# A change to a kernel

A Trainium2 kernel in raw Bass. Each change is traced through the code before it is run; then its result is given, and at the end why.

## The inputs

From the reference program:

~~~python
kernel_name = 'mk_sandwich_d2_jaxref_r8_bb7b89'
~~~

The reference program's inputs, by name, type and shape:

~~~text
L0_attn_hidden_states: float32 [4, 512, 256]
L0_attn_in_proj_w: float32 [4640, 256]
L0_attn_z_bias: float32 [256]
L0_attn_conv_w: float32 [4352, 4]
L0_attn_conv_b: float32 [4352]
L0_attn_D: float32 [32]
L0_attn_out_proj_w: float32 [256, 256]
L0_attn_norm1_w: float32 [256]
L0_attn_norm2_w: float32 [256]
L0_attn_gate_w: float32 [1024, 256]
L0_attn_up_w: float32 [1024, 256]
L0_attn_down_w: float32 [256, 1024]
L0_ffn_w_router: float32 [256, 8]
L0_ffn_w_fc: float32 [8, 256, 256]
L0_ffn_w_proj: float32 [8, 256, 256]
L1_attn_in_proj_w: float32 [512, 256]
L1_attn_gate_proj_w: float32 [512, 256]
L1_attn_out_proj_w: float32 [256, 512]
L1_attn_conv_weight: float32 [512, 4]
L1_attn_conv_bias: float32 [512]
L1_attn_dt_w: float32 [8, 64]
L1_attn_dt_b: float32 [8]
L1_attn_A_log: float32 [8, 64]
L1_attn_B: float32 [8, 64]
L1_attn_C: float32 [8, 64]
L1_attn_D: float32 [8, 64]
L1_ffn_gate: float32 [8, 256]
L1_ffn_expert_bias: float32 [8]
L1_ffn_w1: float32 [8, 128, 256]
L1_ffn_w2: float32 [8, 256, 128]
L1_ffn_w3: float32 [8, 128, 256]
L1_ffn_shared_w1: float32 [128, 256]
L1_ffn_shared_w2: float32 [256, 128]
L1_ffn_shared_w3: float32 [128, 256]
~~~

## The kernel

This version passes the check below. Parts that the changes do not touch are left out, as marked.

~~~python
from contextlib import ExitStack
import numpy as np
import concourse.bass as bass
from concourse import mybir
F32 = mybir.dt.float32
F32R = mybir.dt.float32r
BF16 = mybir.dt.bfloat16
U32 = mybir.dt.uint32
ALU = mybir.AluOpType
ACT = mybir.ActivationFunctionType
P = 128
N_SEQ, SEQ, D = 4, 512, 256
TILES = SEQ // P
KD = D // P
HEADS, STATE, HDIM = 32, 64, 8
PAIRS = HEADS // 2
PW = 2 * HDIM
# ... lines 18 to 23 left out
FF = 1024 // P
EXPERTS = 8
INNER = 512 // P
EPS = 1e-5
MASKED = -1.0e30
CHUNK = 64
CHUNKS = SEQ // CHUNK
# ... lines 31 to 42 stand in the diff
        out[name] = (at, at + width)
        at += width
    return out, at
PARAM_COLS, PARAM_WIDTH = columns(PARAMS)
# ... lines 47 to 56 left out
def mixer0_order():
# ... lines 58 to 60 left out
    for g in range(N_SEQ):
        first = FIRST_PAIR + g * PAIRS
        begin = first - FIRST_PAIR - (2 if g else 0)
        for n, kind in enumerate(("stat", "xn", "norm0", "turn0", "zx", "soft", "sums")):
            pieces.append((begin + n, (kind, g)))
        for m in range(PAIRS):
            u, at = g * PAIRS + m, first + m
            pieces += [(max(at - 2, FIRST_PAIR), ("decay", u)), (max(at - 1, FIRST_PAIR), ("mask", u)),
                       (at, ("proj", u)), (at + 1, ("dots", u)), (at + 2, ("mix", u))]
        for n in range(QUADS):
            quad, at = g * QUADS + n, first + 4 * n
            pieces += [(at, ("quad", quad)), (at + 6, ("intra", quad)), (at + 7, ("inter", quad)),
                       (at + 8, ("comb", quad)), (at + 9, ("move", quad))]
        pieces += [(first + PAIRS + 6, ("gated", g)), (first + PAIRS + 7, ("join", g))]
    return [piece for _, piece in sorted(pieces, key=lambda p: (p[0], within.index(p[1][0])))]
# ... lines 76 to 94 stand in the diff
    with ExitStack() as ctx:
        def sb(name, shape, dt=F32):
            return ctx.enter_context(nc.sbuf_tensor(name, shape, dt))
        def sem(name):
            return ctx.enter_context(nc.semaphore(name))
        MIXER0, LATER = mixer0_order(), later_order()
        ORDER = MIXER0 + LATER
        LAST = N_SEQ - 1
        banks = [ctx.enter_context(nc.psum_tensor(f"bank{i}", [P, 512], F32)) for i in range(4)]
        dots_mem = ctx.enter_context(nc.psum_tensor("dots_mem", [P, 2, 512], F32))
        banks += [dots_mem[:, 0, :], dots_mem[:, 1, :]]
        banks += [ctx.enter_context(nc.psum_tensor(f"bank{i}", [P, 512], F32)) for i in range(6, 8)]
        X = sb("X", [P, N_SEQ * TILES, D])
        XN = sb("XN", [P, N_SEQ * TILES, D])
# ... lines 109 to 114 stand in the diff
        w_gate1 = sb("w_gate1", [P, KD, EXPERTS])
        neg_a = sb("neg_a", [P, INNER])
        junk = sb("junk", [P, D])
        stats = [sb(f"stats{i}", [P, TILES, 12]) for i in range(8)]
        normed0 = sb("normed", [P, TILES, D])
        to_add = [sb(f"to_add{i}", [P, D]) for i in range(2)]
        hT0 = [sb(f"hT{i}", [P, KD, SEQ])[:, :, :] for i in range(2)]
        rowB = [sb(f"rowB{i}", [P, SEQ]) for i in range(2)]
        smalls = [sb(f"smalls{i}", [P, 5, TILES, HEADS]) for i in range(2)]
# ... lines 124 to 130 stand in the diff
            def carve(width):
                at[0] += width
                assert at[0] <= mem.shape[1], (at[0], mem.shape)
                return mem[:, at[0] - width:at[0]]
            return carve
        WIDE = TILES * D
        area = sb("area", [P, 2 * FF * SEQ])
        wide_mem = sb("wide", [P, 4 * WIDE])
        y_mem = sb("y_mem", [P, 4 * WIDE])
        quad_mem = sb("quad_mem", [P, 7680])
        carve = carver(area)
        decay = [carve(2 * TILES * CHUNK) for _ in range(8)]
        rowC = [carve(SEQ) for _ in range(8)]
        carve = carver(wide_mem)
        z_mem, x_mem = zip(*[(carve(WIDE), carve(WIDE)) for _ in range(2)])
        carve = carver(y_mem)
# ... lines 147 to 149 left out
        carve = carver(quad_mem)
        x_padded = [carve(4 * TILES * XW).rearrange("p (n c) -> p n c", c=XW) for _ in range(2)]
        x_dec = [carve(4 * TILES * 2 * PW).rearrange("p (n r h c) -> p n r h c", r=2, h=2, c=HDIM) for _ in range(2)]
        QS = 4 * HDIM * CHUNKS
        states = carve(3 * 2 * QS)
# ... lines 155 to 157 left out
        QY = TILES * CHUNK
        row_decay = [carve(QY) for _ in range(2)]
# ... lines 160 to 166 stand in the diff
        w_up = y_mem[:, 0:MW].rearrange("p (k n) -> p k n", k=KD)
        w_down = down_mem[:, :].rearrange("p (f n) -> p f n", f=FF)
# ... lines 169 to 171 left out
        w1_out = y_mem[:, 2 * W1:3 * W1].rearrange("p (c n) -> p c n", c=INNER)
        dt_blocks = down_mem[:, 0:INNER * P].rearrange("p (c n) -> p c n", c=INNER)
# ... lines 174 to 182 stand in the diff
        WE = EXPERTS * D // 2
# ... lines 184 to 187 left out
        w_s2 = last_weights[:, 3 * WE + 2 * D:3 * WE + 3 * D]
        hT_later = hT0 + [wide_mem[:, (2 + i) * WIDE:(3 + i) * WIDE].rearrange("p (k n) -> p k n", k=KD)
# ... lines 190 to 197 stand in the diff
        out_rows = out.rearrange("b (t p) d -> p (b t) d", p=P)
        def param(name, i=0, n=1):
            a, _ = PARAM_COLS[name]
            return params[:, a + i:a + i + n]
        def const(name):
            a, b = CONST_COLS[name]
            return consts[:, a:b]
# ... lines 205 to 208 left out
        ident = const("identity")
# ... lines 210 to 212 left out
        def take_bank(e, key, b=None):
            if b is None:
                b = turns[0] % (4 if ("join", LAST, TILES - 1) not in use else 6)
                turns[0] += 1
            if uses[b]:
                e.wait_ge(read[b], uses[b])
            uses[b] += 1
            use[key] = (b, uses[b])
            return banks[b], written[b]
        def wait_written(e, *key):
            b, n = use[key]
            e.wait_ge(written[b], n)
            return banks[b], read[b]
        def wait_read(e, *key):
            b, n = use[key]
            e.wait_ge(read[b], n)
        MOVES = 8
        load = {name: sem(f"load_{name}") for name in (
            ["x0", "x1", "x2", "x3", "consts", "params", "zx", "dt"] + [f"B{q}" for q in range(4)]
            + [f"C{q}" for q in range(4)]
            + ["w_out", "w_gate", "w_up", "w_down", "w_router", "w_gate1", "fc", "w_proj", "1in", "1gate", "1out",
               "e1", "e3", "e2", "s13", "s2"])}
        decay_in = [sem(f"decay_in{i}") for i in range(8)]
        rows_in = [sem(f"rows_in{i}") for i in range(2)]
# ... lines 237 to 253 stand in the diff
        SQ = numbers(ORDER, "xn", "sq")
        NORM = numbers(ORDER, "norm0", "norm")
# ... lines 256 to 259 left out
        for piece in ORDER:
# ... lines 261 to 265 left out
        TURN_PIECE = {n: piece for piece, n in TURN.items()}
# ... lines 267 to 275 left out
        def hT_of(layer, g):
            return hT_later[TURN["turn", layer, g] % 4]
        def end_of_hT(piece):
            kind, *rest = piece
# ... lines 280 to 287 stand in the diff
                    ins = e.matmul(psum[:, cols], lhsT, rhs, start=(i == 0), stop=(i == len(pairs) - 1))
                return ins
            for piece in ORDER:
                kind, g = piece[0], piece[-1]
                if kind in ("turn0", "turn"):
                    norm = ("norm" + kind[4:], *piece[1:])
# ... lines 294 to 440 left out
                elif kind in ("route0", "route1"):
                    layer, w = ("e", w_router) if kind == "route0" else ("p", w_gate1)
                    hT = hT_of(layer, g)
# ... lines 444 to 451 left out
                    if kind == "route1":
                        if g == 0:
                            e.wait_ge(load["s13"], 16)
# ... lines 455 to 482 stand in the diff
                    if g == 0:
# ... lines 484 to 488 left out
                elif kind == "gate1":
                    hT = hT_of("n", g)
# ... lines 491 to 513 left out
                        ins.then_inc(sig, 1)
                elif kind == "rows1":
# ... lines 516 to 522 stand in the diff
                    if ex < EXPERTS:
                        if ex == 0:
                            wait_read(e, "rows1", g)
# ... lines 526 to 550 left out
        def scalar(e):
# ... lines 552 to 557 left out
            for piece in ORDER:
# ... lines 559 to 674 left out
                elif kind == "ff":
                    _, g, f = piece
                    if (g, f) == (0, 0):
                        e.wait_ge(inter_done, N_SEQ * QUADS)
                    if f == 0 and g >= 2:
                        wait_written(e, "down", g - 2, TILES - 1)
# ... lines 681 to 698 stand in the diff
                    for c in range(INNER):
# ... lines 700 to 717 left out
                elif kind == "scan1":
                    if g == 0:
                        e.wait_ge(neg_a_done, 1)
                    for c in range(INNER):
                        e.wait_ge(steps1, INNER * g + c + 1)
                        e.activation(dk[:, c, :], dt1[:, c, :], ACT.Exp, scale=neg_a[:, c:c + 1]).then_inc(decays1, 1)
                elif kind == "comb1":
                    for c in range(INNER):
                        e.wait_ge(scan1, INNER * g + c + 1)
# ... lines 727 to 737 stand in the diff
                    e.activation(shared[g % 4][:, :], psum[:, :], ACT.Silu).then_inc(free, 1)
                elif kind == "rows1":
                    psum, free = wait_written(e, "rows1", g)
                    if g >= 2:
                        wait_written(e, "bcast", g - 2, EXPERTS - 1)
                    e.activation(score_rows[g % 2], psum[0:EXPERTS, :], ACT.Copy).then_inc(free, 1)
                elif kind == "expert1" and piece[2] > 0:
                    _, g, ex = piece
# ... lines 746 to 750 left out
        def vector(e):
# ... lines 752 to 764 left out
            def mean_var(piece, sources):
                st = stats_of(piece)
                for t, src in enumerate(sources):
                    e.bn_stats(st[:, t, 0:6], src).then_inc(chain, 1)
                steps[0] += TILES
                e.wait_ge(chain, steps[0])
# ... lines 771 to 777 stand in the diff
                    e.wait_ge(chain, steps[0] + t + 1)
                    e.max_index(ids[:, t, :], r[:, t, 3, :], r[:, t, 0, :]).then_inc(chain, 1)
# ... lines 780 to 786 stand in the diff
            e.wait_ge(neg_a_exp, 1)
            e.tensor_scalar(neg_a[:, :], neg_a[:, :], -1.0, None, ALU.mult).then_inc(neg_a_done, 1)
            for piece in ORDER:
# ... lines 790 to 799 left out
                elif kind in ("norm0", "norm"):
                    st, dst = stats_of(root_of(piece)), normed_of(piece)
                    e.wait_ge(root_done, ROOT[root_of(piece)] + 1)
                    n = NORM[piece]
                    back = 1 if kind == "norm0" or n == N_SEQ else 2
# ... lines 805 to 810 stand in the diff
                        else:
                            ins = e.tensor_scalar(dst[:, t, :], X[:, tile_of(g, t), :], st[:, t, 6:7], st[:, t, 8:9],
                                                  ALU.subtract, ALU.mult)
                        ins.then_inc(norm_done, 1)
# ... lines 815 to 877 left out
                elif kind == "ff":
                    _, g, f = piece
# ... lines 880 to 883 left out
                elif kind == "seen":
                    layer = piece[1]
                    if layer in BEFORE:
                        e.wait_ge(added, TILES * (ADD["add", BEFORE[layer], g] + 1))
                        sources = [X[:, tile_of(g, t), :] for t in range(TILES)]
                    elif layer == "M":
# ... lines 890 to 896 stand in the diff
                            wait_written(e, layer, g, half)
                        sources = [banks[use[layer, g, t // 2][0]][:, t % 2 * D:(t % 2 + 1) * D]
                                   for t in range(TILES)]
                    mean_var(piece, sources)
                elif kind == "add":
# ... lines 902 to 904 left out
                    for t in range(TILES):
# ... lines 906 to 908 left out
                        if layer == "M":
                            src = XN[:, tile_of(g, t), :]
                        elif layer == "E":
                            src = accs[g % 2][:, t, :]
                        else:
                            b = use[layer, g, t // 2][0]
                            src = banks[b][:, t % 2 * D:(t % 2 + 1) * D]
                        ins = e.tensor_scalar(to_add[n % 2][:, :], src, st[:, t, 6:7], st[:, t, 8:9],
# ... lines 917 to 928 stand in the diff
                    steps[0] += 1
                    e.wait_ge(chain, steps[0])
                    e.reciprocal(r[:, :, 4, 3], r[:, :, 4, 2]).then_inc(chain, 1)
                    steps[0] += 1
                    e.wait_ge(chain, steps[0])
# ... lines 934 to 965 stand in the diff
                                                       lambda s, c=c: param("conv1_w", c * TAPS + s))
# ... lines 967 to 971 left out
                elif kind == "scan1":
# ... lines 973 to 980 left out
                    for c in range(INNER):
                        e.wait_ge(drives1, INNER * g + c + 1)
                        e.tensor_tensor_scan(dt1[:, c, :], dk[:, c, :], dt1[:, c, :], 0.0, ALU.mult,
                                             ALU.add).then_inc(scan1, 1)
                elif kind == "comb1":
                    for c in range(INNER):
                        e.wait_ge(readout1, INNER * g + c + 1)
# ... lines 988 to 1000 stand in the diff
                    e.tensor_tensor(r[:, :, 1, :], r[:, :, 1, :], r[:, :, 4, :], ALU.mult).then_inc(top_done, 1)
                    wait_read(e, "shared", g, 0)
                    psum, free = wait_written(e, "shared", g, 1)
                    e.tensor_tensor(shared[g % 4][:, :], psum[:, :], shared[g % 4][:, :], ALU.mult).then_inc(free, 1)
                elif kind == "expert1":
                    _, g, ex = piece
# ... lines 1007 to 1021 left out
        def gpsimd(e):
# ... lines 1023 to 1025 left out
            for piece in ORDER:
# ... lines 1027 to 1038 left out
                    e.tensor_tensor(st[:, :, 8], st[:, :, 9], const("minus_half"), ALU.pow).then_inc(root_done, 1)
# ... lines 1040 to 1051 left out
                elif kind == "quad":
# ... lines 1053 to 1062 left out
                    slots = x_padded[quad % 2].rearrange("p n (s c) -> p n s c", c=HDIM)
# ... lines 1064 to 1069 left out
                    e.tensor_copy(chunk_decay[quad % 2].rearrange("p (x n) -> p x n", x=HDIM),
                                  totals[s % 2][:, 4 * Q:4 * Q + 4, :].rearrange("p q c -> p (q c)").unsqueeze(1)
                                  .to_broadcast([P, HDIM, 4 * CHUNKS])).then_inc(quad_done, 1)
                elif kind == "gated":
                    yT, z = y_bufs[g % 2], z_mem[g % 2].rearrange("p (k n) -> p k n", k=KD)
                    for k in range(KD):
# ... lines 1076 to 1087 stand in the diff
                        wait_read(e, "gate", g, c)
                        e.tensor_tensor(sg[:, c, :], sg[:, c, :], xc[:, c, :], ALU.mult).then_inc(comb1, 1)
                elif kind == "add":
                    layer = piece[1]
                    for t in range(TILES):
# ... lines 1093 to 1097 left out
                        row = X[:, tile_of(g, t), :]
# ... lines 1099 to 1103 left out
        def sync(e):
# ... lines 1105 to 1121 left out
            for piece in ORDER:
# ... lines 1123 to 1147 left out
                elif kind == "move":
                    quad, s, Q = g, g // QUADS, g % QUADS
                    e.wait_ge(comb_done, quad + 1)
                    if Q == 0 and s >= 2:
                        wait_written(e, "join", s - 2, TILES - 1)
                    for q in range(4):
                        at = (Q % 2 * 4 + q) * PW
                        for r in range(2):
# ... lines 1156 to 1161 stand in the diff
                elif piece == ("join", 2):
                    wait_written(e, "join", 2, TILES - 1)
# ... lines 1164 to 1191 left out
def lay_out(a):
# ... lines 1193 to 1206 left out
    row, col = np.arange(P)[:, None], np.arange(P)[None, :]
    const = {
        "identity": row == col, "upto": (row <= col) & (row // CHUNK == col // CHUNK),
        "after": (row > col) & (row // CHUNK == col // CHUNK), "parity": row // CHUNK == np.arange(2)[None, :],
# ... lines 1211 to 1216 stand in the diff
        "params": np.concatenate([param[n] for n, _ in PARAMS], axis=1),
        "consts": np.concatenate([const[n].astype(np.float32) for n, _ in CONSTS], axis=1),
# ... lines 1219 to 1248 left out
~~~

## The check

Each version is built for the chip and then run in the instruction-level simulator with its race detector on. The run must end, and the outputs must be finite and agree with the reference within bounds. A version can fail by a data race, a semaphore race, a deadlock, NaN or inf, wrong values, a read of memory that it has not written, or a refusal by the build. The simulator fills memory that was never written with NaN and refuses most reads of bytes that still belong to an earlier tile. The race detector takes semaphore waits and drains, with what follows from them, as order. Queue order serves between TensorE's matmuls and transposes, except in the row-tile case below; on another engine it does not order a compute instruction's write after an earlier compute instruction's read, whatever the distance. It also counts as data races, when nothing orders them, two engines on one PSUM bank and 32-partition quadrant, reads included; two matmuls from different row tiles of one tiling mode into one bank and quadrant; and two Pool instructions in which different Q7 cores both read or both write the same 16 partitions, the cores being counted from each operand's start partition. A wait on an engine's compute instruction covers its earlier compute instructions. Most reads of SBUF or PSUM bytes last written under another tensor's name are refused, padding included.

## Change 1, to the kernel above

~~~diff
--- before.py
+++ after.py
@@ -31,12 +31,17 @@
 QUADS = PAIRS // 4
 XW = 7 * HDIM
 FIRST_PAIR = 7
+HALVES = 2
+HT = N_SEQ * TILES // HALVES
+BLOCKS = (2 * HT * P - EXPERTS) // P + EXPERTS
+BLOCK_PAIRS = (BLOCKS + 1) // 2
 PARAMS = [("conv_w", CONV_TILES * TAPS), ("conv_b", CONV_TILES), ("norm1", KD), ("norm2", KD),
           ("skip_d", KD), ("z_bias", KD), ("expert_bias", EXPERTS), ("conv1_w", INNER * TAPS),
           ("conv1_b", INNER), ("dt_w", INNER), ("dt_b", INNER), ("a_log", INNER), ("b1", INNER),
           ("c1", INNER), ("d1", INNER)]
 CONSTS = [("identity", P), ("upto", P), ("after", P), ("parity", 2), ("other", 2), ("future", CHUNK), ("same_head", P),
-          ("expert_ids", EXPERTS), ("minus_half", TILES)]
+          ("expert_ids", EXPERTS), ("minus_half", TILES), ("before", P), ("one", EXPERTS), ("carry", EXPERTS * HT),
+          ("starts", HT), ("block_ids", BLOCKS)]
 def columns(table):
     at, out = 0, {}
     for name, width in table:
@@ -76,19 +81,23 @@
 def later_order():
     units = []
     for g in range(N_SEQ):
-        units.append((MLP_AT[g], [("sq", g), ("norm", "m", g), ("turn", "m", g)] + [("ff", g, f) for f in range(FF)]
-                      + [("down", g), ("seen", "M", g), ("add", "M", g)]))
-        units.append((EXPERTS0_AT[g], [("seen", "e", g), ("norm", "e", g), ("turn", "e", g), ("route0", g)]
-                      + [("expert0", g, e) for e in range(EXPERTS + 1)] + [("seen", "E", g), ("add", "E", g)]))
+        units.append((NORM_AT[g], [("sq", g), ("norm", "m", g), ("turn", "m", g)]))
+        units.append((FF_AT[g], [("ff", g, f) for f in range(FF)] + [("down", g), ("seen", "M", g), ("add", "M", g)]))
+        units.append((ROUTE0_AT[g], [("seen", "e", g), ("norm", "e", g), ("turn", "e", g), ("route0", g)]))
+        units.append((COMB0_AT[g], [("comb0", g), ("seen", "E", g), ("add", "E", g)]))
         units.append((MIXER1_AT[g], [("seen", "n", g), ("norm", "n", g), ("turn", "n", g), ("in1", g), ("gate1", g),
                                      ("dt1", g), ("scan1", g), ("comb1", g), ("out1", g), ("seen", "N", g),
                                      ("add", "N", g)]))
         units.append((EXPERTS1_AT[g], [("seen", "p", g), ("norm", "p", g), ("turn", "p", g), ("route1", g),
                                        ("rows1", g)] + [("expert1", g, e) for e in range(EXPERTS + 1)]
                       + [("out2", g), ("seen", "Q", g), ("add", "Q", g)]))
+    for a in range(HALVES):
+        units.append((RANK_AT[a], [("rank", a), ("slots", a)] + [("scatter", a, i) for i in range(4)]))
+        units.append((BLOCKS_AT[a], [("blocks", a, i) for i in range(BLOCK_PAIRS + 3)]))
     return merged(units)
-MLP_AT, EXPERTS0_AT = [0, 9, 18, 27], [36, 45, 54, 63]
-MIXER1_AT, EXPERTS1_AT = [56, 67, 78, 89], [75, 87, 100, 111]
+NORM_AT, FF_AT = [0, 1, 5, 14], [3, 12, 21, 30]
+ROUTE0_AT, RANK_AT, BLOCKS_AT, COMB0_AT = [14, 23, 32, 41], [27, 45], [39, 54], [55, 56, 70, 71]
+MIXER1_AT, EXPERTS1_AT = [58, 69, 80, 91], [69, 80, 91, 102]
 def numbers(order, *kinds):
     return {piece: n for n, piece in enumerate(p for p in order if p[0] in kinds)}
 def build(nc, dram, out):
@@ -109,6 +118,8 @@
         params = sb("params", [P, PARAM_WIDTH])
         consts = sb("consts", [P, CONST_WIDTH])
         w_in = sb("w_in", [P, KD * N_IN])
+        sorted_rows = nc.dram_tensor("sorted_rows", (BLOCKS * P, D), F32).ap()
+        expert_rows = [nc.dram_tensor(f"expert_rows{a}", (BLOCKS * P, D), F32).ap() for a in range(HALVES)]
         down_mem = sb("down_mem", [P, FF * D])
         w_out = sb("w_out", [P, KD, D])
         w_router = sb("w_router", [P, KD, EXPERTS])
@@ -124,7 +135,7 @@
         totals = [sb(f"totals{i}", [P, PAIRS, CHUNKS]) for i in range(2)]
         row_sums = [sb(f"row_sums{i}", [P, P]) for i in range(2)]
         cum_rows = nc.dram_tensor("cum_rows", (N_SEQ, PAIRS, 2, 2, TILES, CHUNK), F32).ap()
-        route = [sb(f"route{i}", [P, TILES, 5, EXPERTS]) for i in range(2)]
+        route = [sb(f"route{i}", [P, TILES, 5, EXPERTS]) for i in range(4)]
         route_ids = [sb(f"route_ids{i}", [P, TILES, EXPERTS], U32) for i in range(2)]
         def carver(mem):
             at = [0]
@@ -160,7 +171,8 @@
         y_quad = [carve(QY) for _ in range(2)]
         y_part = carve(QY)
         w_fc = w_in[:, 0:EXPERTS * KD * D].rearrange("p (e k n) -> p e k n", e=EXPERTS, k=KD)
-        w_proj = w_in[:, EXPERTS * KD * D:2 * EXPERTS * KD * D].rearrange("p (e k n) -> p e k n", e=EXPERTS, k=KD)
+        PROJ_AT = EXPERTS * KD * D
+        w_proj = w_in[:, PROJ_AT:2 * PROJ_AT].rearrange("p (e k n) -> p e k n", e=EXPERTS, k=KD)
         w_in0 = w_in[:, :].rearrange("p (k n) -> p k n", k=KD)
         MW = KD * FF * P
         w_gate = wide_mem[:, 0:MW].rearrange("p (k n) -> p k n", k=KD)
@@ -174,9 +186,31 @@
         shared = [wide_mem[:, i * SEQ:(i + 1) * SEQ] for i in range(4)]
         XB, HE = KD * SEQ // 2, EXPERTS * SEQ // 2
         carve = carver(quad_mem)
-        wides = [carve(WIDE) for _ in range(5)]
+        accs = [carve(WIDE).rearrange("p (t n) -> p t n", t=TILES) for _ in range(2)]
+        x_turned, hidden, h_turned = ([carve(2 * D) for _ in range(2)] for _ in range(3))
+        carve = carver(quad_mem[:, 5 * WIDE:])
+        x_sorted = [carve(2 * D).rearrange("p (b n) -> p b n", n=D) for _ in range(3)]
+        y_sorted = [carve(2 * D).rearrange("p (b n) -> p b n", n=D) for _ in range(2)]
+        picked = wide_mem[:, 0:2 * WIDE].rearrange("p (t n d) -> p t n d", t=TILES, n=2)
+        carve = carver(quad_mem[:, 5 * WIDE:])
         scaled = [carve(XB).bitcast(BF16).rearrange("p (k n) -> p k n", k=KD) for _ in range(3)]
         score_rows = [carve(SEQ)[0:EXPERTS, :] for _ in range(2)]
+        sort = []
+        for a in range(HALVES):
+            table = {}
+            carve = carver(smalls[a][:, :, :, :].rearrange("p i t h -> p (i t h)"))
+            table["hot"] = carve(2 * HT * EXPERTS).rearrange("p (n t e) -> p n t e", n=2, t=HT)
+            for name in ("chosen", "so_far", "earlier", "slot", "over"):
+                table[name] = carve(HT * EXPERTS)
+            table["spread"] = carve(2 * HT * EXPERTS)
+            table["blocks"], table["ends"], table["starts"] = carve(EXPERTS), carve(EXPERTS), carve(EXPERTS)
+            table["slots"] = carve(2 * HT)
+            table["ended"] = smalls[a][:, :, :, :].rearrange("p i t h -> p (i t h)")[:, 0:BLOCKS * EXPERTS].rearrange(
+                "p (b e) -> p b e", b=BLOCKS)
+            carve = carver(totals[a][:, :, :].rearrange("p m c -> p (m c)"))
+            table["index"] = carve(2 * HT).bitcast(U32)
+            table["expert"], table["at"] = carve(BLOCKS), carve(BLOCKS).bitcast(U32)
+            sort.append(table)
         hid_e = [quad_mem[:, i * HE:(i + 1) * HE].bitcast(BF16).rearrange("p (e n) -> p e n", e=EXPERTS)
                  for i in range(2)]
         last_weights = XN[:, :, :].rearrange("p t d -> p (t d)")
@@ -190,8 +224,6 @@
                           for i in range(2)]
         normed = [normed0[:, :, :], y_mem[:, 3 * WIDE:4 * WIDE].rearrange("p (t d) -> p t d", t=TILES)]
         mids = [area[:, i * FF * SEQ:(i + 1) * FF * SEQ].rearrange("p (f n) -> p f n", f=FF) for i in range(2)]
-        hiddens = [w.rearrange("p (k n) -> p k n", k=KD) for w in wides[0:3]]
-        accs = [w.rearrange("p (t n) -> p t n", t=TILES) for w in wides[3:5]]
         inner = area[:, 0:4 * INNER * SEQ].rearrange("p (f n) -> p f n", n=SEQ)
         xc, dt1, sg, dk = (inner[:, i * INNER:(i + 1) * INNER, :] for i in range(4))
         x_rows = dram["x"].rearrange("b (t p) d -> p (b t) d", p=P)
@@ -237,17 +269,22 @@
         y_moved = [sem(f"y_moved{i}") for i in range(4)]
         rows_out = [sem(f"rows_out{g}") for g in range(N_SEQ)]
         out_stored = sem("out_stored")
+        rows_cleared = sem("rows_cleared")
+        scattered = [sem(f"scattered{a}") for a in range(HALVES)]
+        sorted_in = [sem(f"sorted_in{i}") for i in range(3)]
+        sorted_out = [sem(f"sorted_out{a}{i}") for a in range(HALVES) for i in range(2)]
+        rows_picked = [sem(f"rows_picked{t}") for t in range(TILES)]
         (var_done, root_half, root_done, squared, xn_done, norm_done, neg_a_exp, neg_a_done, conv_begun, conv_tap,
          soft_done, a_step, a_done, x_copied, decays_done, edec_done, totals_done, cleared, quad_done, masked, exp_done,
          dots_done, dots_read, btok_done, btok_read, state_done, state_read, scanned, intra_done, inter_done, row_exp,
          part_done, comb_done, gated_step, gated_done, chain, act_chain,
-         to_add_done, added, router_in, top_done, hidden_sq, silu1, dt_sum, dt_abs, steps1,
+         to_add_done, added, router_in, top_done, ranked, slots_done, blocks_known, combined, silu1, dt_sum, dt_abs, steps1,
          decays1, drives1, scan1, readout1, y1, comb1, blocks_done) = (sem(n) for n in (
              "var_done root_half root_done squared xn_done norm_done neg_a_exp neg_a_done conv_begun conv_tap "
              "soft_done a_step a_done x_copied decays_done edec_done totals_done cleared quad_done masked exp_done "
              "dots_done dots_read btok_done btok_read state_done state_read scanned intra_done inter_done row_exp "
              "part_done comb_done gated_step gated_done chain act_chain "
-             "to_add_done added router_in top_done hidden_sq silu1 dt_sum dt_abs steps1 "
+             "to_add_done added router_in top_done ranked slots_done blocks_known combined silu1 dt_sum dt_abs steps1 "
              "decays1 drives1 scan1 readout1 y1 comb1 blocks_done").split())
         ROOT = numbers(ORDER, "stat", "xn", "sq", "seen")
         VAR = numbers(ORDER, "stat", "seen")
@@ -280,8 +317,10 @@
             g = rest[-1]
             if kind == "turn0":
                 return "projC", g * PAIRS + PAIRS - 1
-            return {"m": ("up", g, FF - 1), "e": ("fc", g, EXPERTS - 1, 1), "n": ("gate", g, INNER - 1),
+            return {"m": ("up", g, FF - 1), "e": ("route0", g), "n": ("gate", g, INNER - 1),
                     "p": ("bcast", g, EXPERTS - 1)}[rest[0]]
+        def pair_of_blocks(i):
+            return list(range(2 * i, min(2 * i + 2, BLOCKS)))
         def tensor(e):
             def product(psum, pairs, cols=slice(0, 512)):
                 for i, (lhsT, rhs) in enumerate(pairs):
@@ -455,28 +494,54 @@
                         for i in range(2):
                             psum, sig = take_bank(e, ("shared", g, i))
                             product(psum, [(w_s13[:, i, k, :], hT[:, k, :]) for k in range(KD)]).then_inc(sig, 1)
-                elif kind == "expert0":
-                    _, g, ex = piece
-                    if ex < EXPERTS:
-                        hT = hT_of("e", g)
-                        if (g, ex) == (0, 0):
-                            e.wait_ge(load["fc"], 16)
-                        for k in range(KD):
-                            psum, sig = take_bank(e, ("fc", g, ex, k))
-                            product(psum, [(w_fc[:, ex, j, k * P:(k + 1) * P], hT[:, j, :])
-                                           for j in range(KD)]).then_inc(sig, 1)
-                    if ex > 0:
-                        n = g * EXPERTS + ex - 1
-                        if n == 0:
-                            e.wait_ge(load["w_proj"], 16)
-                        e.wait_ge(hidden_sq, KD * (n + 1))
-                        for half in range(2):
-                            psum, sig = take_bank(e, ("proj0", g, ex - 1, half))
-                            for i in range(2):
-                                t = 2 * half + i
-                                ins = product(psum, [(hiddens[n % 3][:, k, t * P:(t + 1) * P], w_proj[:, ex - 1, k, :])
-                                                     for k in range(KD)], slice(i * D, (i + 1) * D))
-                            ins.then_inc(sig, 1)
+                elif kind == "rank":
+                    a, table = g, sort[g]
+                    psum, sig = take_bank(e, ("rank", a))
+                    e.wait_ge(ranked, a + 1)
+                    one = const("one")[:, 0:1].to_broadcast([P, P])
+                    W = EXPERTS * HT
+                    e.matmul(psum[:, 0:W], const("before"), table["chosen"], start=True, stop=False)
+                    e.matmul(psum[:, 0:W], one, table["earlier"], start=False, stop=True)
+                    e.matmul(psum[:, W:W + EXPERTS], one, table["so_far"][:, HT - 1::HT], start=True,
+                             stop=True).then_inc(sig, 1)
+                elif kind == "blocks":
+                    _, a, i = piece
+                    if (a, i) == (0, 0):
+                        e.wait_ge(load["fc"], 16)
+                        e.wait_ge(load["w_proj"], 16)
+                    def weights_at(b):
+                        return e.value_load(sort[a]["at"][0:1, b:b + 1], min_val=0, max_val=(EXPERTS - 1) * KD * D)
+                    def turned(name, src, i):
+                        psum, sig = take_bank(e, (name, a, i))
+                        for j in range(len(pair_of_blocks(i))):
+                            for k in range(KD):
+                                ins = e.transpose(psum[:, (j * KD + k) * P:(j * KD + k + 1) * P],
+                                                  src[:, j, k * P:(k + 1) * P], ident)
+                        ins.then_inc(sig, 1)
+                    def by_expert(name, src, at, i):
+                        psum, sig = take_bank(e, (name, a, i))
+                        for j, b in enumerate(pair_of_blocks(i)):
+                            expert = weights_at(b)
+                            for k in range(KD):
+                                ins = e.matmul(psum[:, j * D:(j + 1) * D], src[:, (j * KD + k) * P:(j * KD + k + 1) * P],
+                                               w_in[:, bass.ds(expert + (at + k * D), D)], start=(k == 0),
+                                               stop=(k == KD - 1))
+                        ins.then_inc(sig, 1)
+                    if i < BLOCK_PAIRS:
+                        n = a * BLOCK_PAIRS + i
+                        e.wait_ge(sorted_in[n % 3], 16 * (n // 3 + 1))
+                        turned("x_turn", x_sorted[n % 3], i)
+                    if 0 <= i - 1 < BLOCK_PAIRS:
+                        if i == 1:
+                            e.wait_ge(blocks_known, a + 1)
+                        wait_read(e, "x_turn", a, i - 1)
+                        by_expert("fc", x_turned[(i - 1) % 2], 0, i - 1)
+                    if 0 <= i - 2 < BLOCK_PAIRS:
+                        wait_read(e, "fc", a, i - 2)
+                        turned("h_turn", hidden[i % 2].rearrange("p (b n) -> p b n", n=D), i - 2)
+                    if 0 <= i - 3 < BLOCK_PAIRS:
+                        wait_read(e, "h_turn", a, i - 3)
+                        by_expert("proj0", h_turned[(i - 3) % 2], PROJ_AT, i - 3)
                 elif kind == "in1":
                     hT = hT_of("n", g)
                     wait_read(e, "turn", "n", g, KD - 1)
@@ -516,7 +581,7 @@
                     psum, sig = take_bank(e, ("rows1", g))
                     e.wait_ge(top_done, g + 1)
                     for t in range(TILES):
-                        ins = e.transpose(psum[0:EXPERTS, t * P:(t + 1) * P], route[g % 2][:, t, 1, :], ident)
+                        ins = e.transpose(psum[0:EXPERTS, t * P:(t + 1) * P], route[g][:, t, 1, :], ident)
                     ins.then_inc(sig, 1)
                 elif kind == "expert1":
                     _, g, ex = piece
@@ -681,18 +746,32 @@
                     psum, free = wait_written(e, "gate0", g, f)
                     e.activation(mids[g % 2][:, f, :], psum[:, :], ACT.Silu).then_inc(free, 1)
                 elif kind == "route0":
-                    r = route[g % 2]
+                    r = route[g]
                     e.wait_ge(router_in, g + 1)
                     e.activation(r[:, :, 4, 1], r[:, :, 4, 0], ACT.Exp).then_inc(act_chain, 1)
                     steps[0] += 1
-                elif kind == "expert0" and piece[2] < EXPERTS:
-                    _, g, ex = piece
-                    n = g * EXPERTS + ex
-                    if n >= 3:
-                        wait_written(e, "proj0", (n - 3) // EXPERTS, (n - 3) % EXPERTS, 1)
-                    for k in range(KD):
-                        psum, free = wait_written(e, "fc", g, ex, k)
-                        e.activation(hiddens[n % 3][:, k, :], psum[:, :], ACT.Relu).then_inc(free, 1)
+                elif kind == "blocks":
+                    _, a, i = piece
+                    if i < BLOCK_PAIRS:
+                        if i >= 2:
+                            wait_written(e, "fc", a, i - 2)
+                        psum, free = wait_written(e, "x_turn", a, i)
+                        width = D * len(pair_of_blocks(i))
+                        e.activation(x_turned[i % 2][:, 0:width], psum[:, 0:width], ACT.Copy).then_inc(free, 1)
+                    if 0 <= i - 2 < BLOCK_PAIRS:
+                        if i - 2 >= 2:
+                            wait_written(e, "proj0", a, i - 4)
+                        psum, free = wait_written(e, "h_turn", a, i - 2)
+                        width = D * len(pair_of_blocks(i - 2))
+                        e.activation(h_turned[i % 2][:, 0:width], psum[:, 0:width], ACT.Copy).then_inc(free, 1)
+                    if 0 <= i - 3 < BLOCK_PAIRS:
+                        y = y_sorted[(i - 3) % 2]
+                        if i - 3 >= 2:
+                            e.wait_ge(sorted_out[2 * a + (i - 3) % 2], 16 * ((i - 3) // 2))
+                        psum, free = wait_written(e, "proj0", a, i - 3)
+                        nb = len(pair_of_blocks(i - 3))
+                        e.activation(y[:, 0:nb, :], psum[:, 0:nb * D].rearrange("p (b n) -> p b n", n=D),
+                                     ACT.Copy).then_inc(free, 1)
                 elif kind == "in1":
                     if g >= 1:
                         wait_written(e, "N", g - 1, 1)
@@ -727,11 +806,9 @@
                         e.activation(dk[:, c, :], dt1[:, c, :], ACT.Copy, scale=param("c1", c)).then_inc(readout1, 1)
                 elif kind == "route1":
                     psum, free = wait_written(e, "route1", g)
-                    if g >= 2:
-                        wait_written(e, "rows1", g - 2)
-                    elif g == 0:
+                    if g == 0:
                         e.wait_ge(added, TILES * (ADD["add", "E", LAST] + 1))
-                    e.activation(route[g % 2][:, :, 4, :],
+                    e.activation(route[g][:, :, 4, :],
                                  psum[:, 0:TILES * EXPERTS].rearrange("p (t e) -> p t e", t=TILES),
                                  ACT.Sigmoid).then_inc(free, 1)
                     psum, free = wait_written(e, "shared", g, 0)
@@ -771,7 +848,11 @@
                 for t in range(TILES):
                     ins = e.bn_aggr(st[:, t, 6:8], st[:, t, 0:6])
                 ins.then_inc(var_done, 1)
-            def top_two(r, ids):
+            def after(ins):
+                ins.then_inc(chain, 1)
+                steps[0] += 1
+                e.wait_ge(chain, steps[0])
+            def top_two(r, ids, hot):
                 for t in range(TILES):
                     e.max(r[:, t, 3, :], r[:, t, 0, :]).then_inc(chain, 1)
                 for t in range(TILES):
@@ -780,7 +861,7 @@
                 for t in range(TILES):
                     e.wait_ge(chain, steps[0] + TILES + t + 1)
                     for n in range(2):
-                        e.tensor_scalar(r[:, t, 1 + n, :], const("expert_ids"), ids[:, t, n:n + 1], None,
+                        e.tensor_scalar(hot(t, n), const("expert_ids"), ids[:, t, n:n + 1], None,
                                         ALU.is_equal).then_inc(chain, 1)
                 steps[0] += 4 * TILES
                 e.wait_ge(chain, steps[0])
@@ -805,6 +886,9 @@
                     if n >= back:
                         before = NORM_PIECE[n - back]
                         wait_written(e, "turn" + before[0][4:], *before[1:], KD - 1)
+                        if before[:2] == ("norm", "e"):
+                            half = before[2] // 2
+                            e.wait_ge(scattered[half], 16 * 2 * HT)
                     for t in range(TILES):
                         if kind == "norm0" or piece[1] == "m":
                             ins = e.tensor_scalar(dst[:, t, :], XN[:, tile_of(g, t), :], st[:, t, 8:9], None, ALU.mult)
@@ -890,7 +974,7 @@
                         wait_read(e, "down", g, TILES - 1)
                         sources = [XN[:, tile_of(g, t), :] for t in range(TILES)]
                     elif layer == "E":
-                        wait_read(e, "proj0", g, EXPERTS - 1, 1)
+                        e.wait_ge(combined, TILES * (g + 1))
                         sources = [accs[g % 2][:, t, :] for t in range(TILES)]
                     else:
                         for half in range(2):
@@ -917,12 +1001,12 @@
                                               ALU.subtract, ALU.mult)
                         ins.then_inc(read[b] if layer in "NQ" and t % 2 else to_add_done, 1)
                 elif kind == "route0":
-                    r, ids = route[g % 2], route_ids[g % 2]
+                    r, ids = route[g], route_ids[g % 2]
                     psum, free = wait_written(e, "route0", g)
                     e.tensor_copy(r[:, :, 0, :], psum[:, 0:TILES * EXPERTS].rearrange("p (t e) -> p t e", t=TILES)
                                   ).then_inc(free, 1)
                     wait_read(e, "route0", g)
-                    top_two(r, ids)
+                    top_two(r, ids, lambda t, n: sort[g // 2]["hot"][:, n, g % 2 * TILES + t, :])
                     e.tensor_tensor(r[:, :, 4, 0], r[:, :, 3, 1], r[:, :, 3, 0], ALU.subtract).then_inc(router_in, 1)
                     e.wait_ge(act_chain, 2 * N_SEQ + g + 1)
                     e.tensor_scalar(r[:, :, 4, 2], r[:, :, 4, 1], 1.0, None, ALU.add).then_inc(chain, 1)
@@ -934,32 +1018,55 @@
                     e.tensor_tensor(r[:, :, 4, 4], r[:, :, 4, 1], r[:, :, 4, 3], ALU.mult).then_inc(chain, 1)
                     steps[0] += 1
                     e.wait_ge(chain, steps[0])
-                    for t in range(TILES):
-                        e.tensor_scalar(r[:, t, 0, :], r[:, t, 1, :], r[:, t, 4, 3:4], None,
-                                        ALU.mult).then_inc(chain, 1)
-                    for t in range(TILES):
-                        e.wait_ge(chain, steps[0] + t + 1)
-                        e.scalar_tensor_tensor(out=r[:, t, 0, :], in0=r[:, t, 2, :], scalar=r[:, t, 4, 4:5],
-                                               in1=r[:, t, 0, :], op0=ALU.mult, op1=ALU.add).then_inc(chain, 1)
-                    steps[0] += 2 * TILES
-                    e.wait_ge(chain, steps[0])
-                elif kind == "expert0" and piece[2] > 0:
-                    _, g, ex = piece
-                    y = accs[g % 2]
-                    for half in range(2):
-                        psum, free = wait_written(e, "proj0", g, ex - 1, half)
-                        for i in range(2):
-                            t = 2 * half + i
-                            src, wt = psum[:, i * D:(i + 1) * D], route[g % 2][:, t, 0, ex - 1:ex]
-                            if ex == 1:
-                                ins = e.tensor_scalar(y[:, t, :], src, wt, None, ALU.mult)
-                            else:
-                                if i == 0:
-                                    wait_read(e, "proj0", g, ex - 2, half)
-                                ins = e.scalar_tensor_tensor(out=y[:, t, :], in0=src, scalar=wt, in1=y[:, t, :],
-                                                             op0=ALU.mult, op1=ALU.add)
-                            if i == 1:
-                                ins.then_inc(free, 1)
+                elif kind == "rank":
+                    table = sort[g]
+                    after(e.tensor_tensor(table["chosen"].rearrange("p (e t) -> p t e", t=HT), table["hot"][:, 0],
+                                          table["hot"][:, 1], ALU.add))
+                    after(e.tensor_tensor_scan(table["so_far"], const("carry"), table["chosen"], 0.0, ALU.mult, ALU.add))
+                    e.tensor_tensor(table["earlier"], table["so_far"], table["chosen"], ALU.subtract).then_inc(ranked, 1)
+                elif kind == "slots":
+                    table = sort[g]
+                    psum, free = wait_written(e, "rank", g)
+                    W = EXPERTS * HT
+                    after(e.tensor_tensor(table["over"].rearrange("p (e k) -> p e k", k=HT),
+                                          psum[:, W:W + EXPERTS].unsqueeze(2).to_broadcast([P, EXPERTS, HT]),
+                                          const("starts").unsqueeze(1).to_broadcast([P, EXPERTS, HT]), ALU.is_gt))
+                    after(e.tensor_reduce(table["blocks"], table["over"].rearrange("p (e k) -> p e k", k=HT),
+                                          mybir.AxisListType.X, ALU.add))
+                    after(e.tensor_tensor_scan(table["ends"], const("one"), table["blocks"], 0.0, ALU.mult, ALU.add))
+                    after(e.tensor_tensor(table["starts"], table["ends"], table["blocks"], ALU.subtract))
+                    e.scalar_tensor_tensor(out=table["slot"].rearrange("p (e t) -> p e t", t=HT),
+                                           in0=table["starts"].unsqueeze(2).to_broadcast([P, EXPERTS, HT]), scalar=float(P),
+                                           in1=psum[:, 0:W].rearrange("p (e t) -> p e t", t=HT), op0=ALU.mult,
+                                           op1=ALU.add).then_inc(free, 1)
+                    wait_read(e, "rank", g)
+                    after(e.tensor_tensor(table["spread"].rearrange("p (n t e) -> p n t e", n=2, t=HT), table["hot"],
+                                          table["slot"].rearrange("p (e t) -> p t e", t=HT).unsqueeze(1)
+                                          .to_broadcast([P, 2, HT, EXPERTS]), ALU.mult))
+                    after(e.tensor_reduce(table["slots"], table["spread"].rearrange("p (n e) -> p n e", e=EXPERTS),
+                                          mybir.AxisListType.X, ALU.add))
+                    e.tensor_copy(table["index"], table["slots"]).then_inc(slots_done, 1)
+                    after(e.tensor_tensor(table["ended"], table["ends"].unsqueeze(1).to_broadcast([P, BLOCKS, EXPERTS]),
+                                          const("block_ids").unsqueeze(2).to_broadcast([P, BLOCKS, EXPERTS]), ALU.is_le))
+                    after(e.tensor_reduce(table["expert"], table["ended"], mybir.AxisListType.X, ALU.add))
+                    e.tensor_scalar(table["at"], table["expert"], float(EXPERTS - 1), float(KD * D), ALU.min,
+                                    ALU.mult).then_inc(blocks_known, 1)
+                elif kind == "blocks" and 0 <= piece[2] - 1 < BLOCK_PAIRS:
+                    _, a, i = piece
+                    i -= 1
+                    if i >= 2:
+                        wait_written(e, "h_turn", a, i - 2)
+                    psum, free = wait_written(e, "fc", a, i)
+                    width = D * len(pair_of_blocks(i))
+                    e.scalar_tensor_tensor(out=hidden[i % 2][:, 0:width], in0=psum[:, 0:width], scalar=0.0,
+                                           in1=psum[:, 0:width], op0=ALU.max, op1=ALU.mult).then_inc(free, 1)
+                elif kind == "comb0":
+                    r, y = route[g], accs[g % 2]
+                    for t in range(TILES):
+                        e.wait_ge(rows_picked[t], 32 * (g + 1))
+                        after(e.tensor_scalar(y[:, t, :], picked[:, t, 0, :], r[:, t, 4, 3:4], None, ALU.mult))
+                        e.scalar_tensor_tensor(out=y[:, t, :], in0=picked[:, t, 1, :], scalar=r[:, t, 4, 4:5],
+                                               in1=y[:, t, :], op0=ALU.mult, op1=ALU.add).then_inc(combined, 1)
                 elif kind == "in1":
                     for pair in range(2):
                         conv_taps(CONV[piece, pair], [(("in1", g, c), xc[:, c, :],
@@ -988,13 +1095,13 @@
                         e.scalar_tensor_tensor(out=xc[:, c, :], in0=xc[:, c, :], scalar=param("d1", c),
                                                in1=dk[:, c, :], op0=ALU.mult, op1=ALU.add).then_inc(y1, 1)
                 elif kind == "route1":
-                    r, ids = route[g % 2], route_ids[g % 2]
+                    r, ids = route[g], route_ids[g % 2]
                     wait_read(e, "route1", g)
                     e.tensor_tensor(r[:, :, 0, :], r[:, :, 4, :], param("expert_bias", 0, EXPERTS).unsqueeze(1)
                                     .to_broadcast([P, TILES, EXPERTS]), ALU.add).then_inc(chain, 1)
                     steps[0] += 1
                     e.wait_ge(chain, steps[0])
-                    top_two(r, ids)
+                    top_two(r, ids, lambda t, n: r[:, t, 1 + n, :])
                     e.tensor_tensor(r[:, :, 1, :], r[:, :, 1, :], r[:, :, 2, :], ALU.add).then_inc(chain, 1)
                     steps[0] += 1
                     e.wait_ge(chain, steps[0])
@@ -1076,12 +1183,35 @@
                         e.wait_ge(gated_step, KD * g + k + 1)
                         wait_read(e, "z", g, k)
                         e.tensor_tensor(yT[:, k, :], yT[:, k, :], z[:, k, :], ALU.mult).then_inc(gated_done, 1)
-                elif kind == "expert0" and piece[2] < EXPERTS:
-                    _, g, ex = piece
-                    h = hiddens[(g * EXPERTS + ex) % 3]
-                    for k in range(KD):
-                        wait_read(e, "fc", g, ex, k)
-                        e.tensor_tensor(h[:, k, :], h[:, k, :], h[:, k, :], ALU.mult).then_inc(hidden_sq, 1)
+                elif kind == "scatter":
+                    _, a, i = piece
+                    if i == 0:
+                        e.wait_ge(slots_done, a + 1)
+                        e.wait_ge(rows_cleared, 16)
+                        if a == 1:
+                            for k in range(3):
+                                e.wait_ge(sorted_in[k], 16 * len(range(k, BLOCK_PAIRS, 3)))
+                    for t in (2 * i, 2 * i + 1):
+                        g = 2 * a + t // TILES
+                        rows = normed[NORM["norm", "e", g] % 2][:, t % TILES, :]
+                        if t % TILES == 0:
+                            e.wait_ge(norm_done, TILES * (NORM["norm", "e", g] + 1))
+                        for n in range(2):
+                            e.indirect_dma_start(sorted_rows, bass.IndirectOffsetOnAxis(
+                                ap=sort[a]["index"][:, n * HT + t:n * HT + t + 1], axis=0), rows, None
+                                ).then_inc(scattered[a], 16)
+                elif kind == "comb0":
+                    a = g // 2
+                    if g % 2 == 0:
+                        for i in range(2):
+                            e.wait_ge(sorted_out[2 * a + i], 16 * len(range(i, BLOCK_PAIRS, 2)))
+                    if g >= 1:
+                        e.wait_ge(combined, TILES * g)
+                    for t in range(TILES):
+                        for n in range(2):
+                            at = n * HT + g % 2 * TILES + t
+                            e.indirect_dma_start(picked[:, t, n, :], None, expert_rows[a], bass.IndirectOffsetOnAxis(
+                                ap=sort[a]["index"][:, at:at + 1], axis=0)).then_inc(rows_picked[t], 16)
                 elif kind == "comb1":
                     for c in range(INNER):
                         e.wait_ge(y1, INNER * g + c + 1)
@@ -1156,6 +1286,28 @@
                             e.dma_start(y_bufs[s % 2][at:at + PW, Q // 2, :].rearrange("p (t r i) -> p r t i", r=2, i=CHUNK)
                                         [:, r], y_quad[quad % 2][32 * q + r * PW:32 * q + (r + 1) * PW, :]
                                         .rearrange("p (t i) -> p t i", i=CHUNK)).then_inc(y_moved[quad % 4], 16)
+                elif piece == ("join", 0):
+                    e.wait_ge(cleared, 4)
+                    e.dma_start(sorted_rows.rearrange("(b p) d -> p b d", p=P), states[:, 0:D].unsqueeze(1)
+                                .to_broadcast([P, BLOCKS, D])).then_inc(rows_cleared, 16)
+                elif kind == "blocks":
+                    _, a, i = piece
+                    for j in range(3) if i == 0 else (i + 2,):
+                        if j < BLOCK_PAIRS:
+                            n, blocks = a * BLOCK_PAIRS + j, pair_of_blocks(j)
+                            if j == 0:
+                                e.wait_ge(scattered[a], 16 * 2 * HT)
+                            if n >= 3:
+                                wait_written(e, "x_turn", (n - 3) // BLOCK_PAIRS, (n - 3) % BLOCK_PAIRS)
+                            e.dma_start(x_sorted[n % 3][:, 0:len(blocks), :],
+                                        sorted_rows[blocks[0] * P:(blocks[-1] + 1) * P, :]
+                                        .rearrange("(b p) d -> p b d", p=P)).then_inc(sorted_in[n % 3], 16)
+                    if i >= 3:
+                        blocks = pair_of_blocks(i - 3)
+                        wait_read(e, "proj0", a, i - 3)
+                        e.dma_start(expert_rows[a][blocks[0] * P:(blocks[-1] + 1) * P, :]
+                                    .rearrange("(b p) d -> p b d", p=P), y_sorted[(i - 3) % 2][:, 0:len(blocks), :]
+                                    ).then_inc(sorted_out[2 * a + (i - 3) % 2], 16)
                 elif piece == ("gated", 2):
                     e.wait_ge(gated_done, 3 * KD)
                     e.dma_start(w_gate, dram["w_gate"]).then_inc(load["w_gate"], 16)
@@ -1211,6 +1363,10 @@
         "other": np.where(row // CHUNK == np.arange(2)[None, :], 0.0, MASKED),
         "future": np.where(col[:, :CHUNK] < row % CHUNK, MASKED, 0.0), "same_head": row // STATE == col // STATE,
         "expert_ids": np.broadcast_to(np.arange(EXPERTS), (P, EXPERTS)), "minus_half": np.full((P, TILES), -0.5),
+        "before": row < col, "one": np.ones((P, EXPERTS)),
+        "carry": np.broadcast_to(np.arange(EXPERTS * HT) % HT > 0, (P, EXPERTS * HT)),
+        "starts": np.broadcast_to(np.arange(HT) * P, (P, HT)),
+        "block_ids": np.broadcast_to(np.arange(BLOCKS), (P, BLOCKS)),
     }
     return {
         "x": a["L0_attn_hidden_states"],
~~~

### Trace

1. Hunks in order.
 - Constants: HT = 8, BLOCKS = 2040//128 + 8 = 23, BLOCK_PAIRS = 12, five new consts.
 - `later_order`: new units and start tables.
 - DRAM `sorted_rows` and `expert_rows[2]`; `route` goes from 2 to 4 buffers.
 - Views: accs, x_turned, hidden, h_turned, x_sorted, y_sorted and picked; `sort` tables in smalls and totals.
 - Semaphores: rows_cleared, scattered, sorted_in, sorted_out, rows_picked, ranked, slots_done, blocks_known, combined.
 - `end_of_hT` for "e".
 - Tensor: rank and blocks replace expert0.
 - Scalar: blocks copies; the route1 wait keeps only its g == 0 arm.
 - Vector: `after`, `hot`, the norm wait, rank, slots, blocks, comb0.
 - Pool: scatter and comb0 indirect DMAs.
 - Sync: the clear, and blocks in and out.
 - lay_out: the five const arrays.

2. Space. In quad_mem, accs take 2048, the three pairs 3072 (total 5120 = 5·WIDE), x_sorted 1536 and y_sorted 1024. The sum is 7680 columns, exactly the buffer. The second carve, scaled 1536 plus score_rows 1024, also ends at 7680. A smalls buffer holds 5·4·32 = 640 columns; the table uses 128 + 5·64 + 128 + 24 + 16 = 616. `ended` is 184 columns over `hot` and part of `chosen`. The totals view uses 16 + 23 + 23 = 62 of 128. All fit.

3. Does `ended` overwrite live data? Tensor reads `chosen` in rank, and vector's slots begins with `wait_written(e, "rank", g)`. The last read of `hot` is the spread multiply inside `after(...)`, which waits on chain. Both are ordered before the write.

4. Rank in PSUM. The first group covers columns 0:64 with start then stop; the second covers 64:72 with its own start. The Trainium skill's PSUM page says a first matmul clears written bits over the bank and not data, so the closed group's sums survive. The carry mask `arange % HT > 0` restarts each expert's scan, and `so_far[:, HT-1::HT]` picks 8 totals. Slot = 128·starts + rank, a consistent block layout. Legal as far as printed.

5. Block pipeline. For a = 0, i = 0 sync loads j = 0, 1, 2, and i = 1 loads j = 3 after `wait_written(x_turn, 0, 0)`. In a middle trip, i = 5, tensor turns 5, multiplies 4 by fc, turns hidden 3 and multiplies 2 by proj0. Scalar's x_turned[5 % 2] waits for fc 3, which is issued earlier. At i = 14 only proj0 of pair 11 runs, and its single block is handled by `pair_of_blocks`. For i - 3 = 2 the sorted_out wait is 16·1, which matches one earlier store in that slot. No cycle inside a half.

6. The clear at ("join", 0) reads `states[:, 0:D]` after `cleared >= 4`. Whether a scan later writes that slot rests on lines left out, so nothing is concluded.

7. Schedule times. `merged` is left out, but the tables fit one piece per time step. FF_AT[0] = 3 gives eight ff at 3 to 10, down 11, seen 12, add 13, and ROUTE0_AT[0] = 14. Route0 for g = 1 is at 23 + 3 = 26 and RANK_AT[0] = 27. Blocks 0 run at 39 to 53 and BLOCKS_AT[1] = 54. MIXER1 g = 0 runs 58 to 68 and EXPERTS1_AT[0] = 69. Every dependent unit starts just after its source.

8. Norm buffers. Norm m for g = 3 falls at 14 + 1 = 15, and norm e for g = 0 also at 14 + 1 = 15. If m3 is first, m3 = 7, e0 = 8, e1 = 9: e1 reuses m3's buffer, and e2 at 33 waits for scatter issued at 29 to 32. If e0 is first, e0 = 7 and e1 = 9, so e1 would do `e.wait_ge(scattered[half], 16 * 2 * HT)`, a 256 that needs route0 of g = 1, itself after e1. That would be a cycle. The tie rule sits in left-out lines, so this stays a possibility.

9. Layer-1 routing against the last layer-0 add. Question: is `add E 3` ahead of the `route1 0` that waits for it? Scalar's line is `if g == 0: e.wait_ge(added, TILES * (ADD["add", "E", LAST] + 1))`, with LAST = 3. COMB0_AT[3] = 71 gives comb0 at 71, seen E at 72, add E at 73. EXPERTS1_AT[0] = 69 gives seen p 69, norm 70, turn 71, route1 72. So route1 for g = 0 precedes add E for g = 3.

10. The old tables: EXPERTS0_AT[3] = 63 with 15 pieces put add E at 77, and EXPERTS1_AT[0] = 75 put route1 at 78. The margin was one step in the safe direction; it is now one step in the wrong one.

11. Following it through the engines. Scalar at route1 0 stops before `e.activation(route[g]...)`, whose `then_inc(free, 1)` releases the route1 bank. Vector at route1 0 begins with `wait_read(e, "route1", g)`, needing exactly that increment. Vector's add E 3, which writes to_add and increments to_add_done, comes later in its program. Pool's add of layer E needs those to_add rows before `added` can reach the total. So scalar waits for Pool, Pool for vector, vector for scalar. No bank or slot choice breaks the cycle, and it does not depend on the tie, since 72 and 73 differ.

12. Remaining places. comb0 waits 32·(g + 1) on rows_picked[t], two DMAs of 16 each per g, correct; reuse of picked follows `combined >= TILES*g`. Scatter a = 1 waits 16·4 on each sorted_in, matching 12 pairs over three slots. The table `at` is min(expert, 7)·512, within the value_load maximum of 3584. x_sorted against scaled, and hid_e against accs, lie behind the route1 wait just traced.

13. Weighing. The route1 wait on an add that vector issues later is a closed cycle under the time model all the tables fit. The norm tie could produce an earlier stop of the same kind. The clear's source and the `value_load` operands are the main unseen risks. The forecast is a hang on the layer-1 routing of sequence 0.

Verdict before the run: it deadlocks (chance of passing: 12 in 100).

### Result

The version was refused by the build.

~~~text
AssertionError: scalar_tensor_tensor: in0 and in1 cannot both be in PSUM; an instruction reads at most one non-scalar input from PSUM (copy one to SBUF first)
  line 1402, in kernel: build(nc, dram, out)
  line 1339, in build: block.vector(vector)
  line 1061, in vector: e.scalar_tensor_tensor(out=hidden[i % 2][:, 0:width], in0=psum[:, 0:width], scalar=0.0,
~~~

## Trying a fix

The build refuses vector's `blocks` instruction for `hidden[i % 2]`: `in0=psum[:, 0:width]` and `in1=psum[:, 0:width]` are both tensors in PSUM. The Trainium skill's page on PSUM allows a VectorE instruction one such input. Change 1 added this line to form max(x, 0) times x. The printed `slot` and `over` instructions have one PSUM tensor each. The repair needs two vector instructions with a chain wait between, the bank being released by the second. The refusal comes before any run, so the cycle in steps 9 to 11 is untouched: `route1` of sequence 0 at 72 waits for `add` E 3 at 73. Starting all four layer-1 expert units two later puts route1 at 74 and keeps their spacing of 11; moving only the first would cut it to 9.

~~~diff
--- before.py
+++ after.py
@@ -98,5 +98,5 @@
 NORM_AT, FF_AT = [0, 1, 5, 14], [3, 12, 21, 30]
 ROUTE0_AT, RANK_AT, BLOCKS_AT, COMB0_AT = [14, 23, 32, 41], [27, 45], [39, 54], [55, 56, 70, 71]
-MIXER1_AT, EXPERTS1_AT = [58, 69, 80, 91], [69, 80, 91, 102]
+MIXER1_AT, EXPERTS1_AT = [58, 69, 80, 91], [71, 82, 93, 104]
 def numbers(order, *kinds):
     return {piece: n for n, piece in enumerate(p for p in order if p[0] in kinds)}
@@ -1059,6 +1059,7 @@
                     psum, free = wait_written(e, "fc", a, i)
                     width = D * len(pair_of_blocks(i))
-                    e.scalar_tensor_tensor(out=hidden[i % 2][:, 0:width], in0=psum[:, 0:width], scalar=0.0,
-                                           in1=psum[:, 0:width], op0=ALU.max, op1=ALU.mult).then_inc(free, 1)
+                    after(e.tensor_scalar(hidden[i % 2][:, 0:width], psum[:, 0:width], 0.0, None, ALU.max))
+                    e.tensor_tensor(hidden[i % 2][:, 0:width], psum[:, 0:width], hidden[i % 2][:, 0:width],
+                                    ALU.mult).then_inc(free, 1)
                 elif kind == "comb0":
                     r, y = route[g], accs[g % 2]
~~~

The product now reads one tensor from PSUM and one from SBUF. `after` orders the write of the maximum before its read and keeps the chain count in step, and the bank is freed only by the last reader. Route1 0 follows add E 3 at 74 against 73. The new risks are bank or buffer reuse under the shifted order, the norm tie, the clear's source and `value_load`, none of which has run yet. Those weigh heavily. Chance of passing: 40 in 100.

The patched version passed the check.

The run confirms that the refusal is gone and that the shifted order runs. No run tested the shift alone, so the cycle at 72 and 73 is not proven, and those times are a guess at `merged`, which is left out. "The repair needs two vector instructions" is false: scalar could square while copying into `h_turned`, which would leave vector only the maximum, with one PSUM input. The patch cures the refusal, with no order beyond the needed chain wait; it gives up two steps of overlap between the layer-1 expert units and the mixer units. The patched version was not run on a chip.

## Why change 1 failed

The rule that decides the case comes from the message and the Trainium skill's PSUM page. Using the same view twice is no exception to it.

The kernel before the change had no such operand pair: `ACT.Relu` moved each `fc` bank into `hiddens` in SBUF, and Pool squared it there.

On a chip. The build refuses this version, so no program exists and nothing reaches a chip.

The trace in hindsight. Step 5 went through the `blocks` pipeline for waits and slots. It says "multiplies 4 by fc" and never opens the vector instruction that reads that product, so its operands were taken as legal unchecked.

The wait cycle of steps 9 to 11 was not run, because the build stopped first. It is likely real under the one-piece-per-step reading, but the patched version changed both places at once and so does not test it. The ranking in step 13 was wrong in any case, since a refusal while the kernel is built comes before any hang.

Step 7's closing claim, that every dependent unit starts just after its source, is false under its own times: step 9 has route1 for g = 0 one step before the add E 3 that it waits for, and blocks 0 start at 39 although step 8 has their scatter at 29 to 32. The start times behind the tie of step 8 are unchanged in the patched version, which passed, so the tie caused no stop there.

To carry over. When a change fuses two elementwise steps into one VectorE instruction that reads a matmul result, check the memory of each tensor input; at most one may be in PSUM, even if both are the same view.
